# A change to a kernel

A Trainium2 kernel in Tile. Each change is traced through the code before it is run; then its result is given, and at the end why.

## The inputs

The reference program's inputs, by name, type and shape:

~~~text
L0_attn_x: float32 [32, 512, 256]
L0_attn_dn_g: float32 [256]
L0_attn_dn_b: float32 [256]
L0_attn_gates_w: float32 [256, 768]
L0_attn_gates_b: float32 [768]
L0_attn_lr_w: float32 [256, 1]
L0_attn_lr_b: float32 [1]
L0_attn_out_w: float32 [256, 256]
L0_attn_out_b: float32 [256]
L0_attn_mn_g: float32 [256]
L0_attn_mn_b: float32 [256]
L0_attn_w1: float32 [256, 256]
L0_attn_b1: float32 [256]
L0_attn_w2: float32 [256, 256]
L0_attn_b2: float32 [256]
L0_ffn_w_gate: int32 [768, 256]
L0_ffn_w_up: int32 [768, 256]
L0_ffn_w_down: int32 [256, 768]
~~~

## The kernel

This version passes the check below. Parts that the changes do not touch are left out, as marked.

~~~python
from contextlib import ExitStack
from itertools import chain
import concourse.bass as bass
import concourse.tile as tile
from concourse import mybir
from concourse.bass import ts
from concourse.masks import make_identity
from concourse._compat import with_exitstack
F32 = mybir.dt.float32
I32 = mybir.dt.int32
AF = mybir.ActivationFunctionType
ALU = mybir.AluOpType
AX = mybir.AxisListType
P = 128
B = 32
# ... lines 16 to 40 left out
):
    nc = tc.nc
    N, T, C = x.shape
    HID = w_gate.shape[0]
    NT = T // P
    NF = C // P
    NH = HID // P
    NB = P // B
    LEAD = 16
    NS = 2
    NORM, STORE, START, TURN, MIX, EARLY = 3, 8, 13, 15, 28, 56
    BEGIN = 17
    PREPARE = 14 * 1024
    INVERT = 17 * 1024
    INVERT_FIRST = 15 * 1024
    const = ctx.enter_context(tc.tile_pool(name="const", bufs=1))
    ident = const.tile([P, P], F32)
    make_identity(nc, ident)
    half = const.tile([P, NS * NT], F32)
    nc.gpsimd.memset(half, 0.5)
    neghalf = const.tile([P, 2 * NT], F32)
    nc.gpsimd.memset(neghalf, -0.5)
    def zeros(shape, name):
# ... lines 64 to 66 left out
    NC = NS * NT
# ... lines 68 to 70 left out
    wk = ctx.enter_context(tc.tile_pool(name="wk", bufs=2))
    small = ctx.enter_context(tc.tile_pool(name="small", bufs=4))
    dram = ctx.enter_context(tc.tile_pool(name="dram", bufs=2, space=bass.MemoryType.DRAM))
    ps_a = ctx.enter_context(tc.tile_pool(name="ps_a", bufs=3, space=bass.MemoryType.PSUM))
    ps_x = ctx.enter_context(tc.tile_pool(name="ps_x", bufs=1, space=bass.MemoryType.PSUM))
    ps_f = ctx.enter_context(tc.tile_pool(name="ps_f", bufs=4, space=bass.MemoryType.PSUM))
    class Columns:
        def __init__(self, n):
            self.nq = P // (n * NT * NB)
            self.nc = B // self.nq
            self.unit = const.tile([P, self.nc, B], F32, name=f"unit{n}")
            first = wk.tile([B, self.nc, B], F32, tag="wl", name=f"first{n}", bufs=1)
            nc.gpsimd.memset(first, 0.0)
            nc.gpsimd.affine_select(
                out=first, in_=first, pattern=[[-1, self.nc], [1, B]],
                compare_op=ALU.not_equal, fill=1.0, base=0, channel_multiplier=-self.nc,
            )
            row = dram.tile([self.nq, self.nc, B], F32, name=f"row{n}")
            nc.gpsimd.dma_start(row, first[: self.nq])
            nc.gpsimd.dma_start(
                self.unit, row.unsqueeze(0).to_broadcast([P // self.nq, self.nq, self.nc, B])
# ... lines 92 to 96 left out
        return wk.tile([P, NT, C], F32, tag="a", name=name, bufs=6)
    def load_a(s):
        if s.a is None:
            s.a = big(f"a_{s.n}")
        load_x(s.n, s.a)
    sides = []
    class Side:
# ... lines 104 to 107 left out
        def run(self, cols):
            self.owed += cols * self.rate
            while self.owed > 0.0 and not self.over:
                w = next(self.gen, self)
                self.over = w is self
                self.owed -= 1.0 if w is None or self.over else w
        def finish(self):
            for _ in self.gen:
                pass
            self.over = True
            if self in sides:
                sides.remove(self)
# ... lines 120 to 130 left out
    GC = 3 * C + 1
    LAST = P - 1
    CUTS = [(C, 2 * C), (0, C), (2 * C, GC)]
    wa = const.tile([P, NF, C], F32, name="wa")
    lT = const.tile([P, NF, C], F32, name="lT")
    rv = const.tile([P, NF, C], F32, name="rv")
    beside = ps_x.tile([P, 2, C], F32, name="beside")
    wl = beside[:, 0, :]
    growing = beside[:, 1, :].rearrange("p (c r) -> p c r", r=B)
    obrow = const.tile([P, C], F32, name="obrow")
# ... lines 141 to 146 stand in the diff
            self.gb = wk.tile([1, GC], F32, tag="feat", name="gb", bufs=4)
# ... lines 148 to 153 stand in the diff
            nc.sync.dma_start(self.glast, dn_g[C - 1 : C].partition_broadcast(P))
            self.put = wk.tile([P, NF, P], F32, tag="rhs", name="put", bufs=4)
            nc.gpsimd.memset(self.put, 0.0)
            nc.gpsimd.tensor_copy(self.put[:, :, LAST:P], self.dnb.unsqueeze(2))
        def load(self, lo_, hi_, queue):
            top = min(hi_, 3 * C)
            for f in range(NF):
                queue.dma_start(
                    self.gw[f][:, lo_:top], gates_w[f * P : (f + 1) * P, lo_:top]
                )
            queue.dma_start(self.gb[:, lo_:top], gates_b[lo_:top].unsqueeze(0))
            queue.dma_start(
                self.wlast[:, lo_:top], gates_w[C - 1, lo_:top].partition_broadcast(P)
            )
            if hi_ > top:
                for f in range(NF):
                    queue.dma_start(self.gw[f][:, top:hi_], lr_w[f * P : (f + 1) * P, :])
                queue.dma_start(self.gb[:, top:hi_], lr_b.unsqueeze(0))
                queue.dma_start(
# ... lines 173 to 178 stand in the diff
            for f in range(NF):
                nc.tensor.matmul(
                    pb, lhsT=self.put[:, f, :], rhs=self.gw[f][:, cut],
# ... lines 182 to 187 stand in the diff
            for f in range(NF):
                nc.vector.scalar_tensor_tensor(
                    out=self.wt[f][:, cut], in0=self.gw[f][:, cut],
# ... lines 191 to 201 stand in the diff
            self.rooms += 1
            return self.room[:, self.rooms - 1]
        def turned(self, lo_, name):
            dst = self.scratch(name)
            for o in range(NF):
                pt = ps_f.tile([P, 512], F32, tag="mm", name=f"p{name}_{o}")
                for f in range(NF):
                    nc.tensor.transpose(
                        pt[:, ts(f, P)], self.wt[f][:, lo_ + o * P : lo_ + (o + 1) * P], ident
                    )
                nc.scalar.copy(dst[:, o, :], pt[:, :C])
            return dst
        def product(self, dst, leftT, right, name):
            pp = ps_f.tile([P, NF, C], F32, tag="mm", name=f"p{name}")
            for m in range(NF):
                for o in range(NF):
                    nc.tensor.matmul(
                        pp[:, m, :], lhsT=leftT[:, o, ts(m, P)], rhs=right[:, o, :],
# ... lines 220 to 234 stand in the diff
            pl = ps_f.tile([P, C], F32, tag="mm", name="pwl")
            for f in range(NF):
                nc.vector.tensor_scalar(
                    spread_[:, f, :], ident, self.wt[f][:, 3 * C : GC], None, ALU.mult
                )
                nc.tensor.matmul(
# ... lines 241 to 251 stand in the diff
            nc.sync.dma_start(self.obs, out_b.partition_broadcast(P))
    NP = NH // 2
    wdS = const.tile([P, NP, 7, P], F32, name="wdS")
    wgS = const.tile([P, NP, 7, P], F32, name="wgS")
    wuS = const.tile([P, NP, 7, P], F32, name="wuS")
    class Dequant:
        def __init__(self, src, name, place, k):
            rows, self.cols = src.shape
            self.name, self.parts = name, []
            for r0 in range(0, rows // P, k):
                m = min(k, rows // P - r0)
                wi = place[len(self.parts)] if isinstance(place, list) else (
# ... lines 264 to 266 left out
                self.parts.append((r0, m, wi))
            self.src = src
        def load(self):
            for r0, m, wi in self.parts:
# ... lines 271 to 273 left out
        def scale(self):
            for r0, m, wi in self.parts:
                nc.gpsimd.tensor_scalar(wi.bitcast(F32), wi, WSCALE, None, ALU.mult)
        def turn(self, dst):
            for r0, m, wi in self.parts:
                wf = wi.bitcast(F32)
                for cc in range(self.cols // P):
                    pt = ps_f.tile([P, 512], F32, tag="mm", name=f"{self.name}_t{cc}_{r0}")
                    for r in range(m):
                        nc.tensor.transpose(pt[:, ts(r, P)], wf[:, r, ts(cc, P)], ident)
                    dst(cc, r0, m, pt[:, : m * P])
                    yield
    class Stationary:
        def __init__(self, dst):
            self.dst = dst
            self.a21 = wk.tile([P, NP, P], F32, tag="fz", name="a21", bufs=4)
        def put(self, cc, r0, m, pt):
            dst, some = self.dst, slice(r0 // 2, (r0 + m) // 2)
            pt = pt.rearrange("p (j i r) -> p j i r", i=2, r=P)
            nc.scalar.copy(dst[:, some, cc, :], pt[:, :, 0, :])
            nc.scalar.copy(dst[:, some, 3, :] if cc else self.a21[:, some, :], pt[:, :, 1, :])
            if cc == NF - 1 and r0 + m == NH:
                b = lambda i: dst[:, :, i, :]
                two = lambda o, x, y, op: nc.gpsimd.tensor_tensor(o, x, y, op)
                two(b(4), self.a21, b(3), ALU.add)
                two(b(6), b(0), self.a21, ALU.subtract)
                two(b(5), b(4), b(0), ALU.subtract)
                two(b(2), b(1), b(5), ALU.subtract)
    class Combined:
        def __init__(self):
            self.b12 = wk.tile([P, NP, P], F32, tag="fz", name="b12", bufs=4)
        def put(self, cc, r0, m, pt):
            j, k = cc // 2, cc % 2
            nc.scalar.copy(wdS[:, j, k, :], pt[:, :P])
            nc.scalar.copy(wdS[:, j, 6, :] if k else self.b12[:, j, :], pt[:, P:])
            if cc == NH - 1:
                b = lambda i: wdS[:, :, i, :]
                minus = lambda o, x, y: nc.gpsimd.tensor_tensor(o, x, y, ALU.subtract)
                minus(b(5), self.b12, b(0))
                minus(b(3), b(6), b(5))
                minus(b(4), b(6), self.b12)
# ... lines 315 to 325 left out
    class Norm:
# ... lines 327 to 348 left out
        def apply(self, c, dst):
            nc.scalar.activation(
                dst, self.src[:, c, :], AF.Identity,
                bias=self.mr[:, c : c + 1], scale=self.r[:, c : c + 1],
# ... lines 353 to 359 left out
            pt = ps.tile([P, 512], F32, tag="mm", name=f"tp_{tag}_{f}")
# ... lines 361 to 367 left out
    class Turn:
        def __init__(self, tag):
            self.tag = tag
            self.blocks = wk.tile([P, NF * NB, NT, B], F32, tag="turn", name=f"turn_{tag}")
# ... lines 372 to 393 left out
    def normalized(s):
# ... lines 395 to 430 left out
        nc.vector.tensor_copy(s.a[:, :, C - 1 : C], s.r2[:, 1, :].unsqueeze(2))
        yield
        if n // NS == 1:
            s.ag = wk.tile([P, NF, T], F32, tag="aT", name=f"ag_{n}")
        else:
            s.ag = wk.tile([P, NF, T], F32, tag="feat", name=f"ag_{n}", bufs=4)
        if n >= 2 * NS:
# ... lines 438 to 442 left out
            for _ in range(4):
# ... lines 444 to 446 left out
    def rates(s):
        n = s.n
        s.lr = small.tile([P, NT], F32, tag="lr", name=f"lr_{n}", bufs=5)
        for c in range(NT):
            junk = wk.tile([P, C], F32, tag="h", name=f"jl_{n}_{c}", bufs=3)
            nc.vector.tensor_tensor_reduce(
                out=junk, in0=s.a[:, c, :], in1=wl, scale=1.0, scalar=0.0,
                op0=ALU.mult, op1=ALU.add, accum_out=s.lr[:, c : c + 1],
            )
            yield
        nc.gpsimd.tensor_tensor(s.lr, s.lr, s.r2[:, 0, :], ALU.mult)
        yield
    def to_keys(s):
        to_features(s.a, s.ag, f"a{s.n}", ps_f, plain=True)
    def keys(s, o):
        n = s.n
        if o == 0:
            s.kT = wk.tile([P, NF, T], F32, tag="ka", name=f"kT_{n}")
        pk = ps_a.tile([P, 512], F32, tag="mm", name=f"pk_{n}_{o}")
        for f in range(NF):
            nc.tensor.matmul(
                pk, lhsT=wa[:, f, ts(o, P)], rhs=s.ag[:, f, :],
                start=(f == 0), stop=(f == NF - 1),
            )
        if n >= 2 * NS:
            nc.scalar.copy(natural(s.kT[:, o, :]), grouped(pk))
        else:
            nc.scalar.copy(s.kT[:, o, :], pk)
        spend(NF * 512)
    def in_order(s):
        if s.n < 2 * NS:
            s.aT = s.ag
            return
        s.aT = wk.tile([P, NF, T], F32, tag="aT", name=f"aT_{s.n}")
        for f in range(NF):
            nc.scalar.copy(natural(s.aT[:, f, :]), grouped(s.ag[:, f, :]))
# ... lines 483 to 490 stand in the diff
            nc.tensor.matmul(
                pg[:, :w], lhsT=s.kT[:, f, ts(j, P)], rhs=s.kT[:, f, j * P :],
                start=(f == 0), stop=(f == NF - 1),
# ... lines 494 to 500 stand in the diff
        s.gs = wk.tile([P, NT, 2, B], F32, tag="gs", name=f"gs_{s.n}")
        second = s.gd.rearrange("p b (a h r) -> p b a h r", h=2, r=B)[:, :, :, 1, :]
        nc.scalar.copy(s.gs, second)
        s.gs = s.gs.rearrange("p b a r -> p b (a r)")
        for i in range(NB):
            rows = slice(i * B, (i + 1) * B)
            nc.sync.dma_start(
                given[:, i, : B * B].rearrange("b (r c) -> r b c", c=B), s.gd[rows, :, rows]
            )
    def norms(g, given, seqs):
        ss = small.tile([P, NS, NT], F32, tag="ss", name=f"ss_{g}", bufs=2)
        nc.sync.dma_start(
            ss.rearrange("p s t -> p (s t)"),
            given.rearrange("s b i e -> (s b) (i e)")[:, :: B + 1].rearrange("q t -> t q"),
        )
        yield
        kn = small.tile([P, NS, NT], F32, tag="kn", name=f"kn_{g}", bufs=2)
        nc.gpsimd.tensor_tensor(
            kn.rearrange("p s t -> p (s t)"), ss.rearrange("p s t -> p (s t)"), half, ALU.pow
        )
        yield 4
        for slot, s in enumerate(seqs):
            s.kn = kn[:, slot, :]
            nc.gpsimd.tensor_tensor(s.kn, s.kn, s.r2[:, 0, :], ALU.mult)
        yield
# ... lines 526 to 537 stand in the diff
        yield LEAD * B
        few = ps_a.tile([P, 4, P], F32, tag="mm", name=f"few_{g}")
        di, ndi, kept = few[:, 0, :B], few[:, 1, :B], few[:, 2, : B // 2]
        nc.vector.reciprocal(di, diag)
        nc.vector.tensor_scalar(ndi, di, -1.0, None, ALU.mult)
        nc.vector.tensor_tensor(
            blocks, blocks, ndi.unsqueeze(2).to_broadcast([P, B, B]), ALU.mult
        )
        yield B
        work = lambda name: wk.tile([P, ncol, 2, B], F32, tag="xt", name=f"{name}_{g}")
        even, odd = blocks[:, 0::2, :], blocks[:, 1::2, :]
        under = flat[:, B : B * B : 2 * B + 2]
        nc.vector.tensor_copy(kept, under)
        above = ps_a.tile([P, B // 2, B], F32, tag="mm", name=f"above_{g}")
        nc.vector.tensor_tensor(
            above, even, kept.unsqueeze(2).to_broadcast([P, B // 2, B]), ALU.mult
        )
        yield B // 2
        nc.vector.tensor_tensor(odd, odd, above, ALU.add)
# ... lines 557 to 562 left out
        else:
            xc = ps_a.tile([P, ncol, B], F32, tag="mm", name="growing_0")
        over = lambda m: m.unsqueeze(1).to_broadcast([P, ncol, B // 2])
        own = work("own").rearrange("p c a r -> p a c r")[:, :, :, : B // 2]
        nc.vector.tensor_tensor(xc[:, :, 0::2], columns.unit[:, :, 0::2], over(di[:, 0::2]), ALU.mult)
        nc.vector.tensor_tensor(own[:, 0], columns.unit[:, :, 0::2], over(di[:, 0::2]), ALU.mult)
        nc.vector.tensor_tensor(own[:, 0], own[:, 0], over(kept), ALU.mult)
# ... lines 570 to 593 left out
        seqs[0].yb = wk.tile([P, NC, B], F32, tag="yb", name=f"yb_{g}")
        nc.sync.dma_start(seqs[0].yb, found.rearrange("s b i c r -> (i c) (s b) r"))
        for i in range(NB):
            mine = slice(i * B, (i + 1) * B)
# ... lines 598 to 610 left out
        pw = ps_a.tile([P, NC, 2, B], F32, tag="mm", name=f"pw_{n}_32")
# ... lines 612 to 622 left out
        py = ps_a.tile([P, NC, B], F32, tag="mm", name=f"py_{n}_32")
# ... lines 624 to 632 left out
        pw = ps_a.tile([P, NC, 2, B], F32, tag="mm", name=f"pw_{n}_64")
# ... lines 634 to 648 left out
        py = ps_a.tile([P, NC, 2 * B], F32, tag="mm", name=f"py_{n}_64")
# ... lines 650 to 666 left out
                pr = ps_a.tile([P, C], F32, tag="mm", name=f"pr_{n}_{i}")
# ... lines 668 to 677 left out
            pu = ps_a.tile([P, C], F32, tag="mm", name=f"pu_{n}_{i}")
# ... lines 679 to 684 left out
        s.pp = ps_f.tile([P, NF, C], F32, tag="mm", name=f"p{name}_{s.n}")
# ... lines 686 to 694 left out
    def gather(s):
        yield from contract(s, s.dp, s.a, NT, "f")
        s.fT = wk.tile([P, NF, C], F32, tag="fz", name=f"fT_{s.n}", bufs=4)
        nc.scalar.copy(s.fT, s.pp)
        nc.gpsimd.tensor_copy(s.a[:, :, C - 1 : C], s.hlast)
    def through_values(s):
        yield from contract(s, s.fT, rv, NF, "z")
        s.z = wk.tile([P, NF, C], F32, tag="fz", name=f"z_{s.n}", bufs=4)
        nc.scalar.copy(s.z, s.pp)
    def through_keys(s):
        yield from contract(s, lT, s.z, NF, "m", beside=False)
        s.m = wk.tile([P, NF, C], F32, tag="fz", name=f"m_{s.n}", bufs=4)
        nc.scalar.copy(s.m[:, : NF - 1, :], s.pp[:, : NF - 1, :])
        nc.vector.tensor_tensor(s.m[:, NF - 1, :], s.pp[:, NF - 1, :], obrow, ALU.add)
        spend(NF * NF * C)
    class Project:
# ... lines 711 to 713 left out
        def step(self, c):
            if c % 2 == 0:
                self.po = self.ps.tile([P, 2, C], F32, tag="mm", name=f"po_{self.tag}_{c}")
            for f in range(self.nk):
                src = self.srcT[f] if isinstance(self.srcT, list) else self.srcT[:, f, :]
                nc.tensor.matmul(
                    self.po[:, c % 2, :], lhsT=src[:, ts(c, P)], rhs=self.w[:, f, :],
                    start=(f == 0), stop=(f == self.nk - 1),
                )
            if self.factor is not None and c % 2 == 1:
                for i in (c - 1, c):
                    nc.vector.scalar_tensor_tensor(
                        out=self.acc[:, i, :], in0=self.po[:, i % 2, :],
                        scalar=self.factor[:, i : i + 1], in1=self.acc[:, i, :],
                        op0=ALU.mult, op1=ALU.add,
                    )
            elif c % 2 == 1:
                both = self.acc[:, c - 1 : c + 1, :]
                nc.vector.tensor_tensor(both, both, self.po, ALU.add)
            spend(self.nk * C)
    def answer(s):
        pr = Project(ps_f, s.a, s.aT, s.m, NF, f"d{s.n}", s.r2[:, 0, :])
        s.norm = Norm(s.a, f"m{s.n}")
        for c in range(NT):
            pr.step(c)
            if c % 2 == 1:
                s.norm.measure(c - 1)
    def by_tensor(s, stage):
        return s.n < NS or (stage == "f" and s.n >= N - NS)
    def normed(s, stage):
        whole(normed_steps(s, stage))
    def normed_steps(s, stage):
        t = Turn(f"{stage}{s.n}")
        s.turn = t
        if by_tensor(s, stage):
            for c in range(NT):
                s.norm.apply(c, t.plain[:, c, :])
                yield
            return
        for c in range(NT):
            h = wk.tile([P, C], F32, tag="h", name=f"h_{stage}{s.n}_{c}", bufs=3)
            s.norm.apply(c, h)
            t.chunk(h, c)
            yield
        t.send()
    def turned(s, stage):
        s.hT = wk.tile([P, NF, T], F32, tag="feat", name=f"hT_{stage}{s.n}", bufs=4)
        if by_tensor(s, stage):
            to_features(s.turn.plain, s.hT, f"{stage}{s.n}", ps_a)
        else:
            s.turn.fetch(s.hT)
# ... lines 765 to 767 left out
    def biased(s):
        nc.gpsimd.tensor_tensor(
            s.xt, s.xt, b2s.unsqueeze(1).to_broadcast([P, NT, C]), ALU.add
        )
    def residual(s):
        s.acc = s.a
        nc.vector.tensor_tensor(s.acc, s.acc, s.xt, ALU.add)
    def mlp_in(s, o):
        n = s.n
        if o == 0:
            s.act = wk.tile([P, NF, T], F32, tag="ka", name=f"act_{n}")
        pa = ps_f.tile([P, 512], F32, tag="mm", name=f"pa_{n}_{o}")
        for f in range(NF):
            nc.tensor.matmul(
                pa, lhsT=w1s[:, f, ts(o, P)], rhs=s.hT[:, f, :],
                start=(f == 0), stop=(f == NF - 1),
            )
        for c in range(0, NT, NT // 2):
            some = slice(c, c + NT // 2)
            nc.scalar.activation(
                natural(s.act[:, o, :])[:, :, some], grouped(pa)[:, :, some], AF.Relu,
                bias=b1s[:, o : o + 1], scale=1.0,
            )
        spend(NF * 512)
    def mlp_out(s, half_, between=lambda: None):
        if half_ == 0:
            s.project = Project(ps_f, s.acc, s.act, w2s, NF, f"m{s.n}")
            s.norm = Norm(s.acc, f"f{s.n}")
        for c in (2 * half_, 2 * half_ + 1):
            s.project.step(c)
        between()
        s.norm.measure(2 * half_)
    def mixed(s):
        tag = {"tag": "ka"} if s.n % NS == 0 else {"tag": "blocks", "bufs": 1}
        hS = wk.tile([P, 4, T // 2], F32, name=f"hS_{s.n}", **tag)
        t1, t2, t3, t4 = [hS[:, i] for i in range(4)]
        block = lambda f, t: s.hT[:, f, t * (T // 2) : (t + 1) * (T // 2)]
        minus = lambda o, x, y: nc.gpsimd.tensor_tensor(o, x, y, ALU.subtract)
        s.B = {
            1: block(0, 0), 2: block(1, 0), 3: block(1, 1), 4: t4, 5: t1,
            6: t2, 7: t3,
        }
        minus(t1, block(0, 1), block(0, 0))
        yield
        minus(t2, block(1, 1), t1)
        yield
        minus(t3, block(1, 1), block(0, 1))
        yield
        minus(t4, block(1, 0), t2)
        yield
    class Unit:
# ... lines 819 to 837 left out
            self.y = ps_f.tile([P, 512], F32, tag="mm", name=f"py{self.name}")
            self.y = self.y[:, : T // 2]
            self.mul(self.y, 1, True, True)
            self.top = wk.tile([P, 2, T // 2], F32, tag="fz", name=f"top_{self.name}", bufs=4)
            nc.scalar.copy(self.top[:, 0], self.y)
        def p2(self, later):
            self.z = ps_f.tile([P, 2, T // 2], F32, tag="mm", name=f"pz{self.name}")
# ... lines 845 to 851 left out
        def p7(self, later):
# ... lines 853 to 859 left out
            else:
                to = self.out(1, 1)
# ... lines 862 to 885 left out
    def gated(seqs):
        units = []
        for s in seqs:
            s.hid = wk.tile([P, NH, T], F32, tag="hid", name=f"hid_{s.n}")
# ... lines 890 to 892 left out
        for n in range(len(units) + 1):
            new = units[n] if n < len(units) else None
            old = units[n - 1] if n else None
# ... lines 896 to 917 left out
        for _, f in owed:
            f()
    class Down:
# ... lines 921 to 935 left out
            po = (ps_a if self.s.n == N - NS else ps_f).tile([P, 4, P], F32, tag="mm", name=f"po_x_{name}")
# ... lines 937 to 950 left out
        def own(self):
            acc = self.acc
            first = acc[:, :, :P]
            nc.gpsimd.tensor_tensor(first, first, self.x, ALU.add)
            nc.gpsimd.tensor_tensor(acc[:, 0, :P], acc[:, 0, :P], self.e, ALU.add)
        def combined(self, between=lambda: None):
            name = f"{self.s.n}_{self.half}"
            po = ps_f.tile([P, 4, P], F32, tag="mm", name=f"po_y_{name}")
            self.products(po, [(0, (0, 0), 3), (2, (1, 0), 5), (3, (0, 1), 6), (1, (1, 1), 4)])
            between()
            w = wk.tile([P, 3, P], F32, tag="uv", name=f"uv_{name}", bufs=1)
            acc, flat = self.acc, self.acc.rearrange("p c d -> p (c d)")
            twice = lambda m: m.unsqueeze(1).to_broadcast([P, 2, P])
            add = lambda o, x, y: nc.vector.tensor_tensor(o, x, y, ALU.add)
# ... lines 965 to 969 left out
            nc.gpsimd.tensor_tensor(
                flat[:, P:], flat[:, P:], w.rearrange("p b d -> p (b d)"), ALU.add
# ... lines 972 to 979 left out
    def downs(seqs):
        return [Down(s, h) for s in seqs for h in range(NT // 2)]
    n_pairs = N // NS
    pairs = [[Seq(g * NS + i) for i in range(NS)] for g in range(n_pairs)]
    def prepare(seqs):
        for s in seqs:
            yield from normalized(s)
    def solution(seqs):
        yield from merge(seqs)
        gens = [solve(s) for s in seqs]
        while gens:
            for gen in list(gens):
                if next(gen, gens) is gens:
                    gens.remove(gen)
            yield
    def new_given(g):
        return dram.tile([NS, NT, NB, B * B + B], F32, tag="given", name=f"given_{g}")
    def grams(s):
        for j in range(NT):
            gram(s, j)
    def begun(seqs, given):
        gens = norms(seqs[0].n, given, seqs), invert(seqs[0].n, given, seqs)
# ... lines 1002 to 1008 stand in the diff
        more = lambda *between: next(combined, lambda *b: [f() for f in b])(*between)
        step = lambda: rest and next(sol, None)
        more()
        mlp_in(one, 0)
        step()
        norm = normed_steps(two, "m")
        next(norm)
        next(norm)
        mlp_in(one, 1)
        step()
        whole(norm)
        turned(two, "m")
        residual(one)
        if rest:
            sides_[0].finish()
        mlp_out(one, 0, step)
        mlp_out(one, 1)
        step()
        if rest:
            normed(one, "f")
        for d in rest[:2]:
            d.store()
        more(step)
        mlp_in(two, 0)
        residual(two)
        mlp_in(two, 1)
        if not rest:
            normed(one, "f")
        step()
        mlp_out(two, 0)
        step()
        turned(one, "f")
        whole(mixed(one))
        if following:
            load_a(following[0])
        mlp_out(two, 1)
        step()
# ... lines 1046 to 1051 stand in the diff
            residual(s)
        rest[0].combined()
        mlp_in(one, 0)
        mlp_in(one, 1)
        rest[1].combined()
        mlp_out(one, 0)
        mlp_out(one, 1)
        mlp_in(two, 0)
        mlp_in(two, 1)
        normed(one, "f")
        rest[2].combined()
        mlp_out(two, 0)
        mlp_out(two, 1)
        turned(one, "f")
        normed(two, "f")
        whole(mixed(one))
# ... lines 1068 to 1078 stand in the diff
            pass
        for d, _ in quantized:
            d.scale()
        for s in following:
            to_keys(s)
            for o in range(NF):
                keys(s, o)
            in_order(s)
        pb = ps_f.tile([P, NF], F32, tag="mm", name="pb1")
        for o in range(NF):
            for f in range(NF):
                nc.tensor.matmul(
                    pb[:, o : o + 1], lhsT=w1s[:, f, ts(o, P)], rhs=mnb[:, f : f + 1],
                    start=(f == 0), stop=(f == NF - 1),
                )
        nc.vector.tensor_tensor(b1s, b1s, pb, ALU.add)
        for f in range(NF):
# ... lines 1096 to 1139 stand in the diff
    def values_phase(seqs, following, given, downs_left):
        one, two = seqs
        if not following:
            units = iter(downs_left)
            whole(gather(one))
            whole(gather(two))
            fetch_residual(one)
            biased(one)
            whole(through_values(one))
            next(units).both()
            whole(through_keys(one))
            fetch_residual(two)
            biased(two)
            whole(through_values(two))
            answer(one)
            whole(through_keys(two))
            normed(one, "m")
            next(units).both()
            turned(one, "m")
            answer(two)
            normed(two, "m")
            next(units).both()
            next(units).both()
            turned(two, "m")
            return
        a, b = following
        sides_ = sides_of(begun(following, given), INVERT)
        rest_ = chain(*[rates(s) for s in following])
        some = lambda n: [next(rest_, None) for _ in range(n)]
        units = iter(downs_left)
        combined = iter([d.combined for d in downs_left[:2]])
        some(10)
# ... lines 1172 to 1174 left out
        whole(through_values(one))
        some(2)
        next(units).both()
        whole(through_keys(one))
        third = next(units)
        third.plain()
        answer(one)
        third.mix()
        biased(one)
        whole(gather(two))
        normed(one, "m")
        next(combined)()
        fetch_residual(two)
        whole(through_values(two))
        last = next(units)
        last.plain()
        whole(through_keys(two))
        turned(one, "m")
        in_order(a)
        biased(two)
        next(combined)()
        sides_[1].finish()
        next(sides_[0].gen)
        answer(two)
        last.mix()
        in_order(b)
        return sides_
    with tc.manual_schedule(engines={
        mybir.EngineType.PE, mybir.EngineType.DVE, mybir.EngineType.Activation,
        mybir.EngineType.SP, mybir.EngineType.Pool,
    }):
# ... lines 1206 to 1211 stand in the diff
                wk.tile([P, 4 * C], I32, tag="turn", name="integers_g0"),
                wk.tile([P, 2 * C], I32, tag="fz", name="integers_g1", bufs=4),
            ],
        ]
        quantized = [
            (Dequant(w_down, "wd", places[0][:, 0], 2), Combined().put),
# ... lines 1218 to 1225 stand in the diff
            load_a(s)
        w1s = matrix(w1, "w1s")
        w2s = matrix(w2, "w2s")
        b1s = by_feature(b1, "b1s", nc.sync)
        b2s = const.tile([P, C], F32, name="b2s")
# ... lines 1231 to 1254 stand in the diff
        for g in range(n_pairs):
            new = pairs[g]
# ... lines 1257 to 1267 stand in the diff
                if following:
                    given = new_given(g + 1)
                    early = iter([
                        step for q, m in zip(following, given) for step in
                        [lambda q=q, o=o: keys(q, o) for o in range(NF)]
                        + [lambda q=q, j=j: gram(q, j) for j in range(NT)]
                        + [lambda q=q, m=m: give(q, m)]
                    ])
# ... lines 1276 to 1284 stand in the diff
                            d.store()
                    if following and i == TURN + 1:
                        load_a(following[1])
                    if i == NORM:
                        norm = normed_steps(old[1], "f")
                    if NORM <= i < TURN:
                        next(norm, None)
                    if i == TURN:
                        turned(old[1], "f")
                    if i == MIX:
                        mix = mixed(old[1])
                    if i >= MIX and i % 2 == 0:
                        next(mix, None)
                    if i == START and following:
                        prep = Side(prepare(following), 2 * 64, PREPARE)
                for _ in sol:
                    pass
                if prep:
                    prep.finish()
                for step in early:
                    step()
                rest = downs(old)
                sides_ = values_phase(new, following, given, rest)
            older, old = old, new
        last_middle(old, rest)
        work = gated(old)
        rest = []
        for i, _ in enumerate(work):
            if i == 14:
                turned(old[1], "f")
            if i == 34:
                whole(mixed(old[1]))
# ... lines 1317 to 1348 left out
~~~

## The check

Each version is built for the chip and then run in the instruction-level simulator with its race detector on. The run must end, and the outputs must be finite and agree with the reference within bounds. A version can fail by a data race, a semaphore race, a deadlock, NaN or inf, wrong values, a read of memory that it has not written, or a refusal by the build. The simulator fills memory that was never written with NaN and refuses most reads of bytes that still belong to an earlier tile. Tile gives a tile its slot at its first write; tiles of one tag take their slots in the order in which the code first writes them, while other ready work may be reordered; a deadlock over slots is found when the kernel is built. The race detector takes semaphore waits and drains, with what follows from them, as order. Queue order serves between TensorE's matmuls and transposes, except in the row-tile case below; on another engine it does not order a compute instruction's write after an earlier compute instruction's read, whatever the distance. It also counts as data races, when nothing orders them, two engines on one PSUM bank and 32-partition quadrant, reads included; two matmuls from different row tiles of one tiling mode into one bank and quadrant; and two Pool instructions in which different Q7 cores both read or both write the same 16 partitions, the cores being counted from each operand's start partition. A wait on an engine's compute instruction covers its earlier compute instructions. Most reads of SBUF or PSUM bytes last written under another tensor's name are refused, padding included.

## Change 1, to the kernel above

~~~diff
--- before.py
+++ after.py
@@ -141,6 +141,7 @@
     sel = const.tile([1, P], F32, name="sel")
     nc.gpsimd.memset(sel, 0.0)
     nc.gpsimd.memset(sel[:, LAST:P], 1.0)
+    whole = lambda gen: [None for _ in gen]
     class Gates:
         def __init__(self, gw):
             self.gw = gw
@@ -148,6 +149,8 @@
             self.wlast = wk.tile([P, GC], F32, tag="feat", name="wlast", bufs=4)
             self.wt = [wk.tile([P, GC], F32, tag="dp", name=f"wt{f}") for f in range(NF)]
             self.load(*CUTS[0], nc.scalar)
+            self.room = wk.tile([P, NH, NF, C], F32, tag="hid", name="room")
+            self.rooms = 0
             self.dnb = by_feature(dn_b, "dnb", nc.sync)
             self.dng = by_feature(dn_g, "dng", nc.sync)
             self.glast = const.tile([P, 1], F32, name="glast")
@@ -173,6 +176,9 @@
                     self.wlast[:, top:hi_], lr_w[C - 1].partition_broadcast(P)
                 )
         def fold(self, lo_, hi_):
+            self.gain(lo_, hi_)
+            return self.bias(lo_, hi_)
+        def bias(self, lo_, hi_):
             cut = slice(lo_, hi_)
             pb = ps_f.tile([P, 512], F32, tag="mm", name=f"pbias_{lo_}")
             pb = pb[:, : hi_ - lo_]
@@ -182,6 +188,9 @@
                     start=(f == 0), stop=False,
                 )
             nc.tensor.matmul(pb, lhsT=sel, rhs=self.gb[:, cut], start=False, stop=True)
+            return self.wt[NF - 1][:, cut], pb
+        def gain(self, lo_, hi_):
+            cut = slice(lo_, hi_)
             nc.vector.tensor_scalar(
                 self.wlast[:, cut], self.wlast[:, cut], self.glast, None, ALU.mult
             )
@@ -191,11 +200,12 @@
                     scalar=self.dng[:, f : f + 1], in1=self.wlast[:, cut],
                     op0=ALU.mult, op1=ALU.subtract,
                 )
-            nc.vector.tensor_tensor(
-                self.wt[NF - 1][:, cut], self.wt[NF - 1][:, cut], pb, ALU.add
-            )
-        def keys(self):
-            self.fold(*CUTS[0])
+        def shift(self, to, pb):
+            nc.vector.tensor_tensor(to, to, pb, ALU.add)
+        def keys(self, between):
+            folded = self.fold(*CUTS[0])
+            between()
+            self.shift(*folded)
             for f in range(NF):
                 nc.scalar.copy(wa[:, f, :], self.wt[f][:, C : 2 * C])
         def scratch(self, name):
@@ -220,15 +230,15 @@
                         start=(o == 0), stop=(o == NF - 1),
                     )
             nc.scalar.copy(dst, pp)
-        def rest(self):
-            nc.vector.tensor_scalar(obrow, self.obs, ident[:, LAST:P], None, ALU.mult)
-            self.fold(*CUTS[1])
-            self.fold(*CUTS[2])
+        def rest(self, prep):
+            for folded in [self.bias(*cut) for cut in CUTS[1:]]:
+                self.shift(*folded)
             kT_ = self.turned(C, "wkT")
             qT_ = self.turned(0, "wqT")
             vT_ = self.turned(2 * C, "wvT")
             self.product(lT, kT_, qT_, "lT")
             self.product(rv, vT_, self.ow, "rv")
+            whole(prep)
             ones = wk.tile([P, P], F32, tag="wl", name="ones", bufs=1)
             nc.gpsimd.memset(ones, 1.0)
             spread_ = wk.tile([P, NF, P], F32, tag="rhs", name="spread", bufs=4)
@@ -241,11 +251,13 @@
                     pl[:, ts(f, P)], lhsT=ones, rhs=spread_[:, f, :], start=True, stop=True
                 )
             nc.scalar.copy(wl, pl)
+        def gains(self):
+            for cut in CUTS[1:]:
+                self.gain(*cut)
+            nc.vector.tensor_scalar(obrow, self.obs, ident[:, LAST:P], None, ALU.mult)
         def load_rest(self):
             self.load(*CUTS[1], nc.sync)
             self.load(*CUTS[2], nc.sync)
-            self.room = wk.tile([P, NH, NF, C], F32, tag="hid", name="room")
-            self.rooms = 0
             self.ow = self.scratch("ow")
             nc.sync.dma_start(self.ow, out_w.rearrange("(c p) o -> p c o", p=P))
             self.obs = wk.tile([P, C], F32, tag="rhs", name="obs", bufs=4)
@@ -483,8 +495,20 @@
     def gram(s, j):
         n = s.n
         if j == 0:
-            s.gd = wk.tile([P, NT, P], F32, tag="gd", name=f"gd_{n}", bufs=2)
             s.go = {}
+            if n // NS == 1:
+                if n % NS == 0:
+                    pairs[1][1].some = s.some = wk.tile(
+                        [P, NS, NT * (NT + 1) // 2 * P], F32, tag="hid", name="grams",
+                    )
+                mine = s.some[:, n % NS]
+                s.gd = mine[:, : NT * P].rearrange("p (b r) -> p b r", b=NT)
+                end = NT * P
+                for i in range(NT - 1):
+                    s.go[i] = mine[:, end : end + (NT - 1 - i) * P]
+                    end += (NT - 1 - i) * P
+            else:
+                s.gd = wk.tile([P, NT, P], F32, tag="gd", name=f"gd_{n}", bufs=2)
         w = (NT - j) * P
         pg = ps_a.tile([P, 512], F32, tag="mm", name=f"pg_{n}_{j}")
         for f in range(NF):
@@ -494,7 +518,8 @@
             )
         nc.scalar.copy(s.gd[:, j, :], pg[:, 0:P])
         if j < NT - 1:
-            s.go[j] = wk.tile([P, w - P], F32, tag=f"go{j}", name=f"go_{n}_{j}", bufs=2)
+            if n // NS != 1:
+                s.go[j] = wk.tile([P, w - P], F32, tag=f"go{j}", name=f"go_{n}_{j}", bufs=2)
             nc.scalar.copy(s.go[j], pg[:, P:w])
         spend(NF * w)
     def give(s, given):
@@ -526,12 +551,17 @@
     def invert(g, given, seqs):
         blocks = wk.tile([P, B, B], F32, tag="blocks", name=f"blocks_{g}", bufs=1)
         n, nq, ncol = len(seqs), columns.nq, columns.nc
-        nc.sync.dma_start(
-            blocks,
-            given.rearrange("s b i e -> (s b i) e")[:, : B * B].unsqueeze(1).to_broadcast(
-                [n * NT * NB, nq, B * B]
-            ),
-        )
+        parts = n if g == 0 else 1
+        for q in range(parts):
+            rows = slice(q * (n // parts), (q + 1) * (n // parts))
+            nc.sync.dma_start(
+                blocks[q * (P // parts) : (q + 1) * (P // parts)],
+                given[rows].rearrange("s b i e -> (s b i) e")[:, : B * B].unsqueeze(1).to_broadcast(
+                    [n // parts * NT * NB, nq, B * B]
+                ),
+            )
+            if q + 1 < parts:
+                yield
         flat = blocks.rearrange("p i j -> p (i j)")
         diag = flat[:, 0 : B * B : B + 1]
         yield
@@ -1002,7 +1032,6 @@
         for gen in gens[::-1]:
             next(gen)
         return gens
-    whole = lambda gen: [None for _ in gen]
     def middle(old, rest, sides_, sol, following):
         one, two = old
         combined = iter([d.combined for d in rest[2:]])
@@ -1046,6 +1075,35 @@
         if not rest:
             next(sides_[0].gen)
             sides_[0].finish()
+    def first_middle(old, sides_, sol, following):
+        one, two = old
+        step = lambda: next(sol, None)
+        mlp_in(one, 0)
+        norm = normed_steps(two, "m")
+        next(norm)
+        next(norm)
+        mlp_in(one, 1)
+        whole(norm)
+        turned(two, "m")
+        residual(one)
+        mlp_out(one, 0)
+        mlp_out(one, 1)
+        sides_[1].finish()
+        next(sides_[0].gen)
+        sides_[0].finish()
+        mlp_in(two, 0)
+        residual(two)
+        mlp_in(two, 1)
+        normed(one, "f")
+        step()
+        mlp_out(two, 0)
+        step()
+        turned(one, "f")
+        step()
+        whole(mixed(one))
+        load_a(following[0])
+        mlp_out(two, 1)
+        step()
     def last_middle(old, rest):
         one, two = old
         for s in old:
@@ -1068,11 +1126,9 @@
         rest[3].combined()
         for d in rest:
             d.store()
-    def first_values(seqs, following, norms_, inverse, given):
+    def first_values(seqs, following, norms_, inverse, given, prep):
         one, two = seqs
-        for _ in normalized(following[1]):
-            pass
-        gates.rest()
+        gates.rest(prep)
         for _ in inverse:
             pass
         for _ in norms_:
@@ -1096,44 +1152,34 @@
             nc.vector.tensor_scalar(w1s[:, f, :], w1s[:, f, :], mng[:, f : f + 1], None, ALU.mult)
         turns = [d.turn(dst) for d, dst in quantized]
         for turn in turns[:2]:
-            for _ in turn:
-                pass
-        turns = turns[2]
+            whole(turn)
+        for s, m in zip(following, given):
+            grams(s)
+            give(s, m)
+        gens = begun(following, given)
         for s in seqs:
-            for _ in rates(s):
-                pass
+            whole(rates(s))
         for _ in solution(seqs):
-            next(turns, None)
-        for _ in turns:
-            pass
+            next(turns[2], None)
+        whole(turns[2])
+        sides_ = sides_of(gens, INVERT_FIRST)
         whole(gather(one))
         whole(gather(two))
-        gram(following[0], 0)
+        for s in following:
+            whole(rates(s))
         fetch_residual(one)
         biased(one)
         whole(through_values(one))
-        gram(following[0], 1)
         fetch_residual(two)
         biased(two)
         whole(through_values(two))
-        gram(following[0], 2)
         whole(through_keys(one))
-        gram(following[0], 3)
-        give(following[0], given[0])
+        whole(through_keys(two))
         answer(one)
-        whole(through_keys(two))
         normed(one, "m")
         answer(two)
-        gram(following[1], 0)
         turned(one, "m")
-        gram(following[1], 1)
-        gram(following[1], 2)
-        gram(following[1], 3)
-        give(following[1], given[1])
-        for s in following:
-            for _ in rates(s):
-                pass
-        return sides_of(begun(following, given), INVERT_FIRST)
+        return sides_
     def sides_of(gens, cols):
         kn, inverse = gens
         return Side(kn, 0, 1), Side(inverse, B * (LEAD + 4 + 3 * B // 2), cols)
@@ -1206,6 +1252,8 @@
         first = pairs[0]
         gw = [wk.tile([P, GC], F32, tag="a", name=f"gw{f}", bufs=6) for f in range(NF)]
         size = NH * C
+        load_a(first[0])
+        gates = Gates(gw)
         places = [
             wk.tile([P, 2, size], I32, tag="hid", name="integers"),
             [
@@ -1218,8 +1266,6 @@
             (Dequant(w_gate, "wg", places[1], 4), Stationary(wgS).put),
             (Dequant(w_up, "wu", places[0][:, 1], 4), Stationary(wuS).put),
         ]
-        load_a(first[0])
-        gates = Gates(gw)
         load_a(first[1])
         gates.load_rest()
         for s in pairs[1]:
@@ -1231,24 +1277,42 @@
         nc.sync.dma_start(b2s, b2.partition_broadcast(P))
         mng = by_feature(mn_g, "mng", nc.sync)
         mnb = by_feature(mn_b, "mnb", nc.sync)
-        for _ in normalized(first[0]):
-            pass
+        some = lambda gen, n: [next(gen, None) for _ in range(n)]
+        whole(normalized(first[0]))
         to_keys(first[0])
-        gates.keys()
-        for _ in normalized(first[1]):
-            pass
+        prep = normalized(first[1])
+        gates.keys(lambda: some(prep, NT - 1))
+        some(prep, 2)
         given = new_given(0)
-        for i, s in enumerate(first):
-            if i:
-                to_keys(s)
-                for _ in normalized(pairs[1][0]):
-                    pass
-            for o in range(NF):
-                keys(s, o)
-            in_order(s)
-            grams(s)
-            give(s, given[i])
-        norms_, inverse = begun(first, given)
+        some(prep, 2)
+        keys(first[0], 0)
+        some(prep, 1)
+        keys(first[0], 1)
+        some(prep, 1)
+        in_order(first[0])
+        grams(first[0])
+        give(first[0], given[0])
+        inverse = invert(first[0].n, given, first)
+        next(inverse)
+        whole(prep)
+        to_keys(first[1])
+        prep = normalized(pairs[1][0])
+        some(prep, NT + 3)
+        gates.gains()
+        last = normalized(pairs[1][1])
+        some(last, NT + 1)
+        keys(first[1], 0)
+        some(prep, 1)
+        keys(first[1], 1)
+        some(prep, 1)
+        in_order(first[1])
+        grams(first[1])
+        give(first[1], given[1])
+        some(last, NT)
+        whole(prep)
+        next(inverse)
+        norms_ = norms(first[0].n, given, first)
+        next(norms_)
         for d, _ in quantized:
             d.load()
         older = old = None
@@ -1257,11 +1321,14 @@
             following = pairs[g + 1] if g + 1 < n_pairs else None
             if not old:
                 given = new_given(1)
-                sides_ = first_values(new, following, norms_, inverse, given)
+                sides_ = first_values(new, following, norms_, inverse, given, last)
                 rest = []
             else:
                 sol = solution(new)
-                middle(old, rest, sides_, sol, following)
+                if rest:
+                    middle(old, rest, sides_, sol, following)
+                else:
+                    first_middle(old, sides_, sol, following)
                 prep = None
                 solved = False
                 early = iter(())
@@ -1276,9 +1343,7 @@
                 for i, _ in enumerate(gated(old)):
                     if i >= EARLY and i % 2 == 0 and solved:
                         next(early, lambda: None)()
-                    if i == BEGIN and not rest:
-                        sides_[1].finish()
-                    if i % 3 == 2 and (rest or i >= BEGIN + 4):
+                    if i % 3 == 2:
                         solved = next(sol, sol) is sol
                     if i == STORE:
                         for d in rest[2:]:
~~~

### Trace

1. Hunks in order.
 - `whole` moves above `Gates`. `room` (tag "hid") and `rooms` move into the constructor.
 - `fold` splits into `gain` (DVE on `wlast`, `wt`) and `bias` (PE into a `ps_f` bank). `shift` adds the bias, and `keys` takes a `between`.
 - `rest(prep)` uses `bias`/`shift` and drains `prep`. `gains` does the DVE part and `obrow`.
 - `gram`: for n = 2, 3, `gd` and `go` become slices of one "hid" tile `grams`. Other sequences keep tags "gd" and "go{j}", bufs 2.
 - `invert`: the `blocks` load is two DMAs for g = 0, with a yield between them.
 - New `first_middle`. `first_values` emits `grams`/`give`/`begun` of pair 1 before `solution(seqs)`, and the rates of pair 1 later.
 - Main body: `places` comes after `Gates`, the prologue is interleaved, and the solution is stepped from i = 2 in the first gated phase.

2. `room` is named in the constructor and first written by the `ow` DMA in `load_rest`. Is it used earlier? `scratch` is called only by `load_rest` and by `turned` inside `rest`. `rooms = 0` precedes both. Slots follow first writes, so "hid" order is `room`, then `integers` (written at `d.load()`). This closes.

3. The fold split. `gains()` runs before `gates.rest(last)`, so `wlast` and `wt` for CUTS[1:] are scaled before `shift` adds `pb`. `bias` reads `self.gw`, `self.put`, `sel` and `gb`, none of which `gain` writes. The list in `rest` holds two `ps_f` tiles at once, out of bufs 4, and `shift` then frees them. In `keys`, `pb` stays live over `between`, which advances `prep` by NT-1 steps. One live bank out of four leaves room. The operand `to` is `wt[NF-1][:, cut]`, the same bytes as before. This closes.

4. The split `blocks` load. With the shapes n = 2, NT = NB = 4, nq = 128 // 32 = 4: q = 0 gives `blocks[0:64]` from `given[0:1]`, with 1*4*4 = 16 rows times nq 4 = 64 partitions. q = 1 gives `blocks[64:128]` from `given[1:2]`. The first `next(inverse)` follows `give(first[0], given[0])`, and the second follows `give(first[1], given[1])`. No unwritten DRAM is read. For g = 2, parts = 1 and the old DMA results. This closes.

5. The `grams` tile. Per partition it takes 2 * 10 * 128 * 4 = 10240 bytes. In each half, `gd` takes columns 0 to 511, `go[0]` 384 more, `go[1]` 256, `go[2]` 128, ending at 1280 = 10*128. The widths match `pg[:, P:w]`. `s.some` for n = 3 is set by `pairs[1][1].some` while n = 2 runs, and `grams` goes through `following` in order. Indices close.

6. "hid" rotation, bufs 2: `room`, `integers`, `grams`, `hid_0`, `hid_1`. `grams` takes the slot of `room`, whose last reads are the products in `rest`, emitted earlier. `hid_0` takes the slot of `integers`, finished by `whole(turns[2])`. `hid_1` needs the slot of `grams`, so the last read of `go` for pair 1 must be emitted before the first write to `hid_1`. `first_middle` has four `step()` calls. If the second sequence starts near i = 36, which `MIX` = 28 suggests, i = 2, 5, ..., 35 adds twelve, giving sixteen. The yield count of `merge` and `solve` stands in left-out lines, so this stays open as a possibility only.

7. "blocks", bufs 1: `blocks_0`, then `blocks_2` in `begun(following, given)`. The loop `for _ in inverse` has already drained the first inversion in `first_values`. Next is `hS_1` in the gated phase, after `sides_[1].finish()`. This closes.

8. "ka", bufs 2: `kT_0`, `kT_1`, `kT_2`, `kT_3`. The last two are read by the grams, now earlier, before `act_0`. This closes.

9. Which other tiles does the earlier `give` create? `give` writes:
 `s.gs = wk.tile([P, NT, 2, B], F32, tag="gs", name=f"gs_{s.n}")`
 `nc.scalar.copy(s.gs, second)`
 No `bufs` is given, and `wk` has `bufs=2`. So "gs" has two slots. Question: are `gs_0` and `gs_1` free when `gs_2` is first written?

10. Emission before the change: `give(first[0])`, `give(first[1])`, inversion, `solution(seqs)`, and only then `give(following[0])`. In later pairs the early `give` waits for `solved`. So in all the old paths "gs" of one pair was written after the solution of the pair before.

11. Emission now: `gs_0`, `gs_1` in the prologue. In `first_values`, after `turns[:2]`, the loop `for s, m in zip(following, given): grams(s); give(s, m)` writes `gs_2` and `gs_3`. `for _ in solution(seqs)` comes only after that. Four tiles therefore want two slots unless the first two were already done with.

12. Who reads `s.gs`? `give` itself sends `s.gd` to DRAM, not `s.gs`. `norms` reads `given` and `r2`. The printed part of `invert` reads `given`, `columns.unit` and its own tiles. `gs` holds the odd 32-column blocks, reshaped to `p b (a r)`, which is the operand for joining 32-wide inverses into 64-wide ones. That fits the tiles `pw_{n}_32`/`py_{n}_32`, which come after `yb` is loaded from `found`. Those lines are left out, but `solution` begins with `yield from merge(seqs)` and no other printed consumer exists. The reads of `gs_0` and `gs_1` thus fall in `solution(seqs)`, after the writes of `gs_2` and `gs_3`.

13. Consequence. The ACT copy into `gs_2` must wait for the release of `gs_0`, which waits for PE reads in the merge. The emission sits inside `tc.manual_schedule` with all five engines listed, so the copy cannot slip behind the solution. Under that fixed order, ACT work of the solution behind that copy never starts. The release also comes from instructions later in the order. That is a cycle over slots, found at build.

14. Is the parallel case for "gd" and "go" avoided? Yes: pair 1 uses `grams`, so `gd_0` and `go_0_*` keep their slots through the solution. The relief covers `gd` and `go` but not `gs`. `given` (dram), `ss` and `kn` (bufs 2, one tile of each per pair) hold both pairs, and "yb" has one tile per pair, so these close.

15. `first_middle` order: `sides_[1].finish()` completes the inversion, `next(sides_[0].gen)` and `finish()` complete `kn`, and the first `step()` follows. `lr` has bufs 5 for `lr_0` to `lr_3`. Nothing is found here.

16. Weighing. The "gs" rotation is first and holds on every schedule, provided the merge or solve reads `s.gs`. The `hid_1`/`grams` question is a second, merely possible slot cycle of the same kind. No race or wrong value was found. The forecast is a deadlock over slots, reported at build.

Verdict before the run: it deadlocks (chance of passing: 13 in 100).

### Result

The version deadlocked.

~~~text
DeadlockException: Deadlock detected!
Tile gs_2_711 (needed by I-712, InstTensorCopy from kernel.py::528) is waiting for a slot of tag 'gs' of pool 'wk' (bufs=2); all of that tag's slots are held by gs_0_285, gs_1_396.
Tile pg_3_3_732 (needed by I-733, InstMatmult from kernel.py::515) is waiting for a slot of tag 'mm' of pool 'ps_a' (bufs=3); all of that tag's slots are held by pg_3_0_717, pg_3_1_722, pg_3_2_727.
If the tiles on a line above must be live at the same time, raise bufs= for their tag or give some of them another tag.
  line 1409, in kernel: with _tile.TileContext(nc) as tc:
~~~

## Trying a fix

Steps 9 to 13 found it: gs_2_711, needed by I-712 at line 528, waits while gs_0_285 and gs_1_396 hold tag gs (bufs=2). Behind it pg_3_3_732 lacks a ps_a bank for I-733. Pair 1 needs its own gs storage; tile grams can lend it.

~~~diff
--- before.py
+++ after.py
@@ -500,5 +500,5 @@
                 if n % NS == 0:
                     pairs[1][1].some = s.some = wk.tile(
-                        [P, NS, NT * (NT + 1) // 2 * P], F32, tag="hid", name="grams",
+                        [P, NS, NT * (NT + 1) // 2 * P + NT * 2 * B], F32, tag="hid", name="grams",
                     )
                 mine = s.some[:, n % NS]
@@ -508,4 +508,7 @@
                     s.go[i] = mine[:, end : end + (NT - 1 - i) * P]
                     end += (NT - 1 - i) * P
+                s.gs = mine[:, end : end + NT * 2 * B].rearrange(
+                    "p (b a r) -> p b a r", b=NT, a=2
+                )
             else:
                 s.gd = wk.tile([P, NT, P], F32, tag="gd", name=f"gd_{n}", bufs=2)
@@ -524,5 +527,6 @@
         spend(NF * w)
     def give(s, given):
-        s.gs = wk.tile([P, NT, 2, B], F32, tag="gs", name=f"gs_{s.n}")
+        if s.n // NS != 1:
+            s.gs = wk.tile([P, NT, 2, B], F32, tag="gs", name=f"gs_{s.n}")
         second = s.gd.rearrange("p b (a h r) -> p b a h r", h=2, r=B)[:, :, :, 1, :]
         nc.scalar.copy(s.gs, second)
~~~

Pair 1 no longer asks for tag gs, so its copies need not wait for the first solution. The grams tile grows from 10240 to 12288 bytes per partition. The integer tiles of 4 * C and 2 * C suggest NH = 6, and then room already takes 12288, so no space is added. The remaining risk is hid_1, which needs the grams slot before the number of solution steps is known; it outweighs any view error. Chance of passing: 77 in 100.

The patched version passed the check.

The run confirms that the slot deadlock is gone, and it shows none over `hid_1`; the patched version was not run on a chip. The patch cures the fault and keeps the change's early `give`. The slot of `grams` now waits for the reads of the `gs` slices too. `NH = 6` was inferred from tile shapes around left-out lines. The message also offers raising `bufs` for the tag; that was not run.

## Why change 1 failed

The rule is that a tile's slot can pass on only after its last use, and under the fixed order that use must not depend on work that stands behind the waiting write on its engine. It comes from the slots of tag "gs" and `tc.manual_schedule`. Before the change, `give` of pair 1 came after `solution(seqs)`, where the readers of `gs_0` and `gs_1` likely sit, so two slots were enough.

On a chip. The build stops while the instructions are being ordered, so no program exists and nothing reaches a chip.

The trace in hindsight. Right cause: steps 9 to 13 decided it, by counting four `gs` tiles on two slots before `solution(seqs)`. Step 12 rested on left-out lines for the reader of `s.gs`; the message confirms that both slots were still held, but does not name the readers. Step 13 left out the link that the message shows: with ACT stopped, the `ps_a` slots held by `pg_3_0` to `pg_3_2` stop PE at `pg_3_3`. Step 6's doubt about `hid_1` behind `grams` rested on unseen yield counts. The patched version keeps `grams` in "hid" and the order of emission, and it builds, so that cycle does not arise there.

To carry over. When a change emits the next pair's producers before the present pair's solution, count for every tag that they write, small ones such as `gs` included, the tiles still to be read against `bufs`. Giving new room to `gd` and `go` does not cover `gs`, the tile copied from `gd`.
